# A change to a kernel

A Trainium2 kernel in Tile. Each change is traced through the code before it is run; then its result is given, and at the end why.

## The inputs

From the reference program:

~~~python
kernel_name = 'mk_sandwich_d1_jaxref_r8_31ab17'
~~~

The reference program's inputs, by name, type and shape:

~~~text
L0_attn_x: float32 [8, 256, 256]
L0_attn_w_qkv: float32 [3072, 256]
L0_attn_w_o: float32 [256, 2048]
L0_attn_qn_g: float32 [128]
L0_attn_qn_b: float32 [128]
L0_attn_kn_g: float32 [128]
L0_attn_kn_b: float32 [128]
L0_ffn_gate_w: float32 [8, 256]
L0_ffn_w_gate: float32 [8, 256, 176]
L0_ffn_w_up: float32 [8, 256, 176]
L0_ffn_w_down: float32 [8, 176, 256]
L0_ffn_shgate_w: float32 [256]
L0_ffn_shw_gate: float32 [256, 352]
L0_ffn_shw_up: float32 [256, 352]
L0_ffn_shw_down: float32 [352, 256]
~~~

## The kernel

This version passes the check below.

~~~python
import math
from contextlib import ExitStack
import concourse.bass as bass
import concourse.tile as tile
from concourse import mybir
from concourse.masks import make_identity
from concourse._compat import with_exitstack
F32 = mybir.dt.float32
U32 = mybir.dt.uint32
I32 = mybir.dt.int32
BF16 = mybir.dt.bfloat16
AX = mybir.AxisListType
AF = mybir.ActivationFunctionType
ALU = mybir.AluOpType
PSUM = bass.MemoryType.PSUM
DRAM = bass.MemoryType.DRAM
P = 128
B, S, HID = 8, 256, 256
H, HKV, D = 16, 4, 128
REP = H // HKV
NT = S // P
NTILES = B * NT
KC = HID // P
ROPE_BASE = 1000000.0
EPS = 1e-5
E, TOPK, HE, HS = 8, 2, 176, 352
NSH = -(-HS // P)
NR = E + 1
TB = 256
EH = E * HE + HS
T = B * S
NB = T * TOPK // P + E - 1
LB = 4
NEG = -1.0e30
@with_exitstack
def block_kernel(
    ctx: ExitStack,
    tc: tile.TileContext,
    x,
    wqkvT,
    woT,
    qn_g,
    qn_b,
    kn_g,
    kn_b,
    gwT,
    wg,
    wu,
    wd,
    cos,
    ssin,
    sel,
    out,
):
    nc = tc.nc
    scale = 1.0 / math.sqrt(D)
    HD = D // 2
    const = ctx.enter_context(tc.tile_pool(name="const", bufs=1))
    wpool = ctx.enter_context(tc.tile_pool(name="wpool", bufs=1))
    dram = ctx.enter_context(tc.tile_pool(name="dram", bufs=1, space=DRAM))
    q4pool = ctx.enter_context(tc.tile_pool(name="q4pool", bufs=5))
    small = ctx.enter_context(tc.tile_pool(name="small", bufs=6))
    x_all = const.tile([P, NTILES, HID], F32, name="x_all")
    xfT = const.tile([P, KC, NTILES * P], F32, name="xfT")
    chosen = const.tile([P, NTILES, TOPK, E], F32, name="chosen")
    place = const.tile([P, NTILES, TOPK], F32, name="place")
    share = const.tile([P, NTILES, TOPK + 1], F32, name="share")
    wo_sb = wpool.tile([P, H, HID], F32, tag="wo", name="wo_sb")
    gw_sb = const.tile([P, KC, NR], F32, name="gw_sb")
    sgu_sb = const.tile([P, KC, 2, HS], F32, name="sgu_sb")
    sd_sb = const.tile([P, NSH, HID], F32, name="sd_sb")
    xf_rows = dram.tile([T, HID], F32, name="xf_rows")
    ys = dram.tile([NB * P, HID], F32, name="ys")
    member = const.tile([P, P], F32, name="member")
    cg = {s: const.tile([P, NT, D], F32, name=f"cg_{s}") for s in "qk"}
    sg = {s: const.tile([P, NT, D], F32, name=f"sg_{s}") for s in "qk"}
    bb = {s: const.tile([P, NT, D], F32, name=f"bb_{s}") for s in "qk"}
    def load_x(b):
        nc.sync.dma_start(
            out=x_all[:, b * NT : (b + 1) * NT, :],
            in_=x[b].rearrange("(t p) d -> p t d", p=P),
        )
    w_all = wpool.tile([P, 6, KC, 512], F32, tag="w", name="w_qkv")
    def load_w(g):
        nc.sync.dma_start(
            out=w_all[:, g],
            in_=wqkvT[:, g * 512 : (g + 1) * 512].rearrange("(c p) o -> p c o", p=P),
        )
        return w_all[:, g]
    groups = [4, 5, 0, 1, 2, 3]
    load_x(0)
    w_qkv = {4: load_w(4)}
    sh = ctx.enter_context(tc.tile_pool(name="sh", bufs=2))
    scratch = sh.tile([P, NSH * TB // D, D], F32, tag="hT", name="scratch")
    cos_sb, sin_sb = scratch[:, 0:NT], scratch[:, NT : 2 * NT]
    gb = {}
    for s, ga, ba in (("k", kn_g, kn_b), ("q", qn_g, qn_b)):
        for n, a in (("g", ga), ("b", ba)):
            gb[s, n] = sh.tile([P, 1, D], F32, tag=f"{n}_{s}", name=f"{n}_{s}", bufs=1)
            nc.sync.dma_start(out=gb[s, n][:, 0, :], in_=a.partition_broadcast(P))
        if s == "k":
            nc.sync.dma_start(out=cos_sb, in_=cos.rearrange("(t p) d -> p t d", p=P))
            nc.sync.dma_start(out=sin_sb, in_=ssin.rearrange("(t p) d -> p t d", p=P))
    for g in groups[1:]:
        w_qkv[g] = load_w(g)
        if g == 0:
            load_x(1)
    for b in range(2, B):
        load_x(b)
    nc.sync.dma_start(out=wo_sb, in_=woT.rearrange("(h p) o -> p h o", p=P))
    nc.sync.dma_start(out=gw_sb, in_=gwT.rearrange("(c p) e -> p c e", p=P))
    for j, w in enumerate((wg, wu)):
        nc.sync.dma_start(
            out=sgu_sb[:, :, j, :], in_=w[:, E * HE :].rearrange("(c p) h -> p c h", p=P)
        )
    nc.sync.dma_start(
        out=sd_sb[:, : HS // P, :],
        in_=wd[E * HE : E * HE + HS // P * P, :].rearrange("(c p) d -> p c d", p=P),
    )
    nc.sync.dma_start(out=sd_sb[: HS % P, HS // P, :], in_=wd[E * HE + HS // P * P :, :])
    ident = const.tile([P, P], F32, name="ident")
    make_identity(nc, ident)
    nhalf = const.tile([P, REP], F32, name="nhalf")
    nc.gpsimd.memset(nhalf, -0.5)
    identb = const.tile([P, P], BF16, name="identb")
    mask = const.tile([P, REP, P], BF16, name="mask")
    nc.gpsimd.memset(mask, 0.0)
    nc.gpsimd.affine_select(
        out=mask,
        in_=mask,
        compare_op=ALU.is_ge,
        fill=NEG,
        base=0,
        pattern=[[0, REP], [-1, P]],
        channel_multiplier=1,
    )
    iota_e = const.tile([P, E], F32, name="iota_e")
    nc.gpsimd.iota(
        iota_e, pattern=[[1, E]], base=0, channel_multiplier=0,
        allow_small_or_imprecise_dtypes=True,
    )
    before = const.tile([P, P], BF16, name="before")
    nc.gpsimd.memset(before, 1.0)
    nc.gpsimd.affine_select(
        out=before, in_=before, compare_op=ALU.is_gt, fill=0.0, base=0,
        pattern=[[1, P]], channel_multiplier=-1,
    )
    ones = const.tile([P, P], BF16, name="ones")
    nc.gpsimd.memset(ones, 1.0)
    count = const.tile([P, E], BF16, name="count")
    nc.gpsimd.memset(count, 0.0)
    first = const.tile([P, E], F32, name="first")
    nc.gpsimd.iota(
        first, pattern=[[T, E]], base=0, channel_multiplier=0,
        allow_small_or_imprecise_dtypes=True,
    )
    number = const.tile([P, NTILES], F32, name="number")
    nc.gpsimd.iota(
        number, pattern=[[P, NTILES]], base=0, channel_multiplier=1,
        allow_small_or_imprecise_dtypes=True,
    )
    nc.gpsimd.memset(member, 0.0)
    iota_p = const.tile([P, P], F32, name="iota_p")
    nc.gpsimd.iota(
        iota_p, pattern=[[1, P]], base=0, channel_multiplier=0,
        allow_small_or_imprecise_dtypes=True,
    )
    sqs = []
    for j in range(2):
        sq = const.tile([P, REP, D + 4], F32, name=f"sq_{j}")
        nc.gpsimd.memset(sq[:, :, D : D + 1], EPS)
        sqs.append(sq)
    def tables(s):
        g_b = gb[s, "g"].to_broadcast([P, NT, D])
        o_b = gb[s, "b"].to_broadcast([P, NT, D])
        so = sh.tile([P, NT, D], F32, tag="sl", name=f"so_{s}")
        nc.vector.tensor_mul(cg[s], cos_sb, g_b)
        nc.vector.tensor_mul(bb[s], cos_sb, o_b)
        for lo, hi in ((0, HD), (HD, 0)):
            a, z = slice(lo, lo + HD), slice(hi, hi + HD)
            nc.vector.tensor_mul(sg[s][:, :, a], sin_sb[:, :, a], g_b[:, :, z])
            nc.vector.tensor_mul(so[:, :, a], sin_sb[:, :, a], o_b[:, :, z])
        nc.vector.tensor_add(bb[s], bb[s], so)
        if s == "q":
            for tab in (cg[s], sg[s], bb[s]):
                nc.vector.tensor_scalar_mul(tab, tab, scale)
    def centre(g):
        heads = w_qkv[g].rearrange("p c (h d) -> p (c h) d", d=D)
        wm = small.tile([P, KC * REP], F32, tag="wm", name=f"wm_{g}")
        nc.vector.tensor_reduce(out=wm, in_=heads, axis=AX.X, op=ALU.add)
        nc.vector.tensor_scalar_mul(wm, wm, 1.0 / D)
        nc.vector.tensor_tensor(
            out=heads, in0=heads,
            in1=wm[:, :, None].to_broadcast([P, KC * REP, D]), op=ALU.subtract,
        )
    stats = {}
    def norm_stats(src, name):
        st = small.tile([P, 6], F32, tag="st", name=f"st_{name}")
        mv = small.tile([P, 2], F32, tag="mv", name=f"mv_{name}")
        nc.vector.bn_stats(st, src)
        nc.vector.bn_aggr(mv, st)
        rstd = small.tile([P, 1], F32, tag="rstd", name=f"rstd_{name}")
        nc.vector.tensor_scalar_add(mv[:, 1:2], mv[:, 1:2], EPS)
        nc.gpsimd.tensor_tensor(rstd, mv[:, 1:2], nhalf[:, 0:1], ALU.pow)
        stats[name] = mv[:, 0:1], rstd
    def norm_apply(dst, src, name):
        mean, rstd = stats.pop(name)
        nc.vector.tensor_scalar(dst, src, mean, rstd, ALU.subtract, ALU.mult)
    ps_mm = ctx.enter_context(tc.tile_pool(name="ps_mm", bufs=2, space=PSUM))
    ps_tr = ctx.enter_context(tc.tile_pool(name="ps_tr", bufs=2, space=PSUM))
    ps_sc = ctx.enter_context(tc.tile_pool(name="ps_sc", bufs=2, space=PSUM))
    ps_av = ctx.enter_context(tc.tile_pool(name="ps_av", bufs=1, space=PSUM))
    ps_o = ctx.enter_context(tc.tile_pool(name="ps_o", bufs=1, space=PSUM))
    shared = {}
    def hidden_units(tb, hT, c):
        m = min(P, HS - c * P)
        ts = slice(tb * TB, (tb + 1) * TB)
        pg = ps_mm.tile([P, TB], F32, tag="mm", name=f"g_{tb}_{c}")
        pool, tag = ((ps_av, "av"), (ps_o, "o"))[(tb * NSH + c) % 2]
        pu = pool.tile([P, TB], F32, tag=tag, name=f"u_{tb}_{c}")
        for j, ps in enumerate((pg, pu)):
            for k in range(KC):
                nc.tensor.matmul(
                    ps[:m, :],
                    lhsT=sgu_sb[:, k, j, c * P : c * P + m],
                    rhs=xfT[:, k, ts],
                    start=(k == 0),
                    stop=(k == KC - 1),
                )
        sl = sh.tile([P, TB], F32, tag="sl", name=f"sl_{tb}_{c}")
        nc.scalar.activation(sl[:m, :], pg[:m, :], AF.Silu)
        nc.vector.tensor_mul(hT[:m, c, :], sl[:m, :], pu[:m, :])
    def leave(tb, hT, j):
        i = tb * (TB // P) + j
        ps = ps_sc.tile([P, HID], F32, tag="sc", name=f"sd_{i}")
        for c in range(NSH):
            m = min(P, HS - c * P)
            nc.tensor.matmul(
                ps,
                lhsT=hT[:m, c, j * P : (j + 1) * P],
                rhs=sd_sb[:m, c, :],
                start=(c == 0),
                stop=(c == NSH - 1),
            )
        nc.scalar.activation(
            shared[i // 4][:, i % 4, :], ps, AF.Copy, scale=share[:, i, TOPK : TOPK + 1]
        )
    def shared_steps():
        steps = []
        hT = {}
        def begin(tb):
            hT[tb] = sh.tile([P, NSH, TB], F32, tag="hT", name=f"hT_{tb}")
            if tb % 2 == 0:
                shared[tb // 2] = q4pool.tile([P, 4, HID], F32, tag="q4", name="q4")
        for tb in range(T // TB + 1):
            for c in range(NSH):
                if tb < T // TB:
                    if c == 0:
                        steps.append(lambda tb=tb: (begin(tb), hidden_units(tb, hT[tb], 0)))
                    else:
                        steps.append(lambda tb=tb, c=c: hidden_units(tb, hT[tb], c))
                if c < TB // P and tb > 0:
                    steps.append(lambda tb=tb - 1, j=c: leave(tb, hT[tb], j))
        return steps
    todo = shared_steps()
    def fill(n):
        for f in todo[:n]:
            f()
        del todo[:n]
    with ExitStack() as actx:
        akv = actx.enter_context(tc.tile_pool(name="akv", bufs=2))
        aot = actx.enter_context(tc.tile_pool(name="aot", bufs=12))
        xw = actx.enter_context(tc.tile_pool(name="xw", bufs=2))
        rw = actx.enter_context(tc.tile_pool(name="rw", bufs=3))
        sw = actx.enter_context(tc.tile_pool(name="sw", bufs=3))
        projections = [(g, t) for g in groups for t in range(NT)]
        units = [(g, t, r) for g in range(HKV) for t, r in ((0, 0), (1, 0), (1, 2))]
        NS = len(units)
        assert NS == len(projections)
        seqs = [{"xnT": {}, "qT": {}, "oT": {}} for _ in range(B)]
        now = {}
        def prepare(b, t):
            i = b * NT + t
            norm_stats(x_all[:, i, :], f"x_{i}")
        def prepared(b, t):
            i = b * NT + t
            xn = xw.tile([P, HID], F32, tag="xn", name=f"xn_{i}")
            norm_apply(xn, x_all[:, i, :], f"x_{i}")
            now["xn", i] = xn
        def turn_x(b, t):
            i = b * NT + t
            xn = now.pop(("xn", i))
            tr = ps_tr.tile([P, KC, P], F32, tag="tr", name=f"tx_{i}")
            for c in range(KC):
                nc.tensor.transpose(tr[:, c, :], xn[:, c * P : (c + 1) * P], ident)
            xnT = xw.tile([P, KC, P], F32, tag="xnT", name=f"xnT_{i}", bufs=4)
            nc.vector.tensor_copy(xnT, tr)
            seqs[b]["xnT"][t] = xnT
        def multiply(b, j):
            g, t = projections[j]
            ps = ps_mm.tile([P, REP, D], F32, tag="mm", name=f"qkv_{b}_{j}")
            for c in range(KC):
                nc.tensor.matmul(
                    ps.rearrange("p h d -> p (h d)"),
                    lhsT=seqs[b]["xnT"][t][:, c, :],
                    rhs=w_qkv[g][:, c, :],
                    start=(c == 0),
                    stop=(c == KC - 1),
                )
            now["mm", b, j] = ps
        def square(b, j):
            g, t = projections[j]
            ps = now["mm", b, j]
            if g == 5:
                if t == 0:
                    seqs[b]["v"] = akv.tile([P, NT, HKV * D], F32, tag="v", name=f"v_{b}")
                nc.scalar.copy(seqs[b]["v"][:, t, :], ps.rearrange("p h d -> p (h d)"))
                return
            now["sq", b, j] = sqs[(b * NS + j) % len(sqs)]
            nc.scalar.activation(now["sq", b, j][:, :, :D], ps, AF.Square, scale=D**-0.5)
        def deviation(b, j):
            if projections[j][0] == 5:
                return
            ve = small.tile([P, REP], F32, tag="ves", name=f"ves_{b}_{j}")
            nc.vector.tensor_reduce(
                out=ve, in_=now.pop(("sq", b, j))[:, :, : D + 1], axis=AX.X, op=ALU.add
            )
            now["ve", b, j] = ve
        def power(b, j):
            if projections[j][0] == 5:
                return
            rstd = small.tile([P, REP], F32, tag="rstds", name=f"rstds_{b}_{j}")
            nc.gpsimd.tensor_tensor(rstd, now.pop(("ve", b, j)), nhalf, ALU.pow)
            now["rstd", b, j] = rstd
        def normalise(b, j):
            if projections[j][0] == 5:
                return
            ps, rstd = now.pop(("mm", b, j)), now.pop(("rstd", b, j))
            qn = rw.tile([P, REP, D], F32, tag="qn", name=f"qn_{b}_{j}", bufs=2)
            for h in range(REP):
                nc.scalar.activation(
                    qn[:, h, :], ps[:, h, :], AF.Copy, scale=rstd[:, h : h + 1]
                )
            now["qn", b, j] = qn
        def which(j):
            g, t = projections[j]
            return "k" if g == 4 else "q", t
        def rope_cos(b, j):
            if projections[j][0] == 5:
                return
            s, t = which(j)
            t1 = rw.tile([P, REP, D], F32, tag="t1", name=f"t1_{b}_{j}")
            nc.vector.tensor_mul(
                t1, now["qn", b, j], cg[s][:, t : t + 1, :].to_broadcast([P, REP, D])
            )
            now["t1", b, j] = t1
        def rope_sin(b, j):
            if projections[j][0] == 5:
                return
            s, t = which(j)
            qn = now.pop(("qn", b, j))
            t2 = rw.tile([P, REP, D], F32, tag="t2", name=f"t2_{b}_{j}", bufs=2)
            for lo, hi in ((0, HD), (HD, 0)):
                nc.gpsimd.tensor_tensor(
                    t2[:, :, lo : lo + HD],
                    qn[:, :, hi : hi + HD],
                    sg[s][:, t : t + 1, lo : lo + HD].to_broadcast([P, REP, HD]),
                    ALU.mult,
                )
            now["t2", b, j] = t2
        def rope_offset(b, j):
            if projections[j][0] == 5:
                return
            s, t = which(j)
            t2 = now["t2", b, j]
            nc.gpsimd.tensor_tensor(
                t2, t2, bb[s][:, t : t + 1, :].to_broadcast([P, REP, D]), ALU.add
            )
        def rope_sum(b, j):
            if projections[j][0] == 5:
                return
            t1 = now["t1", b, j]
            nc.vector.tensor_add(t1, t1, now.pop(("t2", b, j)))
        def turn_heads(b, j):
            g, t = projections[j]
            if g == 5:
                return
            if t == 0:
                if g == 4:
                    seqs[b]["kT"] = akv.tile([P, HKV, S], F32, tag="kT", name=f"kT_{b}")
                else:
                    seqs[b]["qT"][g] = q4pool.tile([P, REP, S], F32, tag="q4", name="q4")
            dst = seqs[b]["kT"] if g == 4 else seqs[b]["qT"][g]
            tr = ps_tr.tile([P, REP, P], F32, tag="tr", name=f"tq_{b}_{j}")
            t1 = now.pop(("t1", b, j))
            for h in range(REP):
                nc.tensor.transpose(tr[:, h, :], t1[:, h, :], ident)
            nc.scalar.copy(dst[:, :, t * P : (t + 1) * P], tr)
        def shape(u):
            return (REP, P) if units[u][1] == 0 else (2, 2 * P)
        def score(b, u):
            g, t, r0 = units[u]
            nh, w = shape(u)
            sc = ps_sc.tile([P, nh, w], F32, tag="sc", name=f"sc_{b}_{u}")
            def product(h, k, **flags):
                nc.tensor.matmul(
                    sc[:, h, k * P : (k + 1) * P],
                    lhsT=seqs[b]["qT"][g][:, r0 + h, t * P : (t + 1) * P],
                    rhs=seqs[b]["kT"][:, g, k * P : (k + 1) * P],
                    **flags,
                )
            if t == 1:
                for h in range(nh):
                    product(h, 0, start=True, stop=True)
            nc.tensor.matmul(
                sc[:, :, w - P :], lhsT=identb, rhs=mask[:, :nh, :], start=True, stop=False
            )
            for h in range(nh):
                product(h, t, start=False, stop=(h == nh - 1))
            now["sc", b, u] = sc
        def maximum(b, u):
            nh, w = shape(u)
            nm = small.tile([P, nh], F32, tag="nmx", name=f"nmx_{b}_{u}")
            nc.vector.tensor_reduce(
                out=nm, in_=now["sc", b, u], axis=AX.X, op=ALU.max, negate=True
            )
            now["nm", b, u] = nm
        def exponential(b, u):
            nh, w = shape(u)
            sc, nm = now.pop(("sc", b, u)), now.pop(("nm", b, u))
            ex = sw.tile([P, nh, w], F32, tag="ex", name=f"ex_{b}_{u}")
            rs = small.tile([P, nh], F32, tag="rs", name=f"rs_{b}_{u}")
            for h in range(nh):
                nc.scalar.activation(
                    ex[:, h, :], sc[:, h, :], AF.Exp,
                    bias=nm[:, h : h + 1], accum_out=rs[:, h : h + 1],
                )
            now["ex", b, u], now["rs", b, u] = ex, rs
        def inverse(b, u):
            rr = small.tile([P, shape(u)[0]], F32, tag="rr", name=f"rr_{b}_{u}")
            nc.vector.reciprocal(rr, now.pop(("rs", b, u)))
            now["rr", b, u] = rr
        def weights(b, u):
            nh, w = shape(u)
            ex, rr = now["ex", b, u], now.pop(("rr", b, u))
            if nh == REP:
                nc.gpsimd.tensor_tensor(
                    ex, ex, rr[:, :, None].to_broadcast([P, nh, w]), ALU.mult
                )
            else:
                for h in range(nh):
                    nc.scalar.activation(
                        ex[:, h, :], ex[:, h, :], AF.Copy, scale=rr[:, h : h + 1]
                    )
        def turn_weights(b, u):
            t = units[u][1]
            ex = now.pop(("ex", b, u))
            tr = ps_tr.tile([P, 4, P], F32, tag="tr", name=f"tp_{b}_{u}")
            for c in range(4):
                h, k = (c, 0) if t == 0 else (c % 2, c // 2)
                nc.tensor.transpose(tr[:, c, :], ex[:, h, k * P : (k + 1) * P], ident)
            now["tp", b, u] = tr
        def copy_weights(b, u):
            pT = sw.tile([P, 4 * P], F32, tag="pT", name=f"pT_{b}_{u}", bufs=2)
            nc.vector.tensor_copy(pT, now.pop(("tp", b, u)).rearrange("p c q -> p (c q)"))
            now["pT", b, u] = pT
        def value(b, u):
            g, t, r0 = units[u]
            nh = shape(u)[0]
            if r0 == 0:
                seqs[b]["oT"][g, t] = aot.tile(
                    [P, REP, P], F32, tag="oT", name=f"oT_{b}_{g}_{t}"
                )
                now["av"] = ps_av.tile([P, REP, P], F32, tag="av", name=f"av_{b}_{u}")
            pT = now.pop(("pT", b, u))
            for k in range(t + 1):
                nc.tensor.matmul(
                    now["av"][:, r0 : r0 + nh, :].rearrange("p h q -> p (h q)"),
                    lhsT=seqs[b]["v"][:, k, g * D : (g + 1) * D],
                    rhs=pT[:, k * nh * P : (k + 1) * nh * P],
                    start=(k == 0),
                    stop=(k == t),
                )
        def copy_value(b, u):
            g, t, r0 = units[u]
            if r0 + shape(u)[0] == REP:
                nc.scalar.copy(seqs[b]["oT"][g, t], now["av"])
        def output(b, i):
            t, h = divmod(i, H)
            if h == 0:
                pool, tag = (ps_o, "o") if b + 1 < B else (ps_mm, "mm")
                now["o", b, t] = pool.tile([P, HID], F32, tag=tag, name=f"o_{b}_{t}")
            nc.tensor.matmul(
                now["o", b, t],
                lhsT=seqs[b]["oT"][h // REP, t][:, h % REP, :],
                rhs=wo_sb[:, h, :],
                start=(h == 0),
                stop=(h == H - 1),
            )
        def residual(b, t):
            norm_stats(now["o", b, t], f"o_{b * NT + t}")
        def residual_sum(b, t):
            i = b * NT + t
            y = xw.tile([P, HID], F32, tag="y", name=f"y_{i}")
            norm_apply(y, now.pop(("o", b, t)), f"o_{i}")
            nc.gpsimd.tensor_tensor(x_all[:, i, :], x_all[:, i, :], y, ALU.add)
        def inner(b, t):
            i = b * NT + t
            norm_stats(x_all[:, i, :], f"f_{i}")
        def inner_rows(b, t):
            i = b * NT + t
            xf = xw.tile([P, HID], F32, tag="xf", name=f"xf_{i}")
            norm_apply(xf, x_all[:, i, :], f"f_{i}")
            nc.sync.dma_start(out=xf_rows[i * P : (i + 1) * P, :], in_=xf)
            now["xf", i] = xf
        def turn_inner(b, t):
            i = b * NT + t
            xf = now.pop(("xf", i))
            tr = ps_tr.tile([P, KC, P], F32, tag="tr", name=f"tf_{i}")
            for c in range(KC):
                nc.tensor.transpose(tr[:, c, :], xf[:, c * P : (c + 1) * P], ident)
            nc.scalar.copy(xfT[:, :, i * P : (i + 1) * P], tr)
        def route(b, t):
            i = b * NT + t
            ps = ps_tr.tile([P, NR], F32, tag="tr", name=f"r_{i}")
            for c in range(KC):
                nc.tensor.matmul(
                    ps,
                    lhsT=xfT[:, c, i * P : (i + 1) * P],
                    rhs=gw_sb[:, c, :],
                    start=(c == 0),
                    stop=(c == KC - 1),
                )
            now["r", i] = ps
            m8 = small.tile([P, 8], F32, tag="m8", name=f"m8_{i}")
            nc.vector.max(m8, ps[:, :E])
            i8 = small.tile([P, 8], U32, tag="i8", name=f"i8_{i}")
            nc.vector.max_index(i8, m8, ps[:, :E])
            f8 = small.tile([P, TOPK], F32, tag="f8", name=f"f8_{i}")
            nc.vector.tensor_copy(f8, i8[:, :TOPK])
            nc.vector.tensor_tensor(
                out=chosen[:, i], in0=iota_e[:, None, :].to_broadcast([P, TOPK, E]),
                in1=f8[:, :, None].to_broadcast([P, TOPK, E]), op=ALU.is_equal,
            )
            ch = small.tile([P, E], BF16, tag="ch", name=f"ch_{i}")
            nc.vector.tensor_add(ch, chosen[:, i, 0], chosen[:, i, 1])
            now["ch", i] = ch
            dd = small.tile([P, 2], F32, tag="dd", name=f"dd_{i}")
            nc.vector.tensor_sub(dd[:, 0:1], m8[:, 1:2], m8[:, 0:1])
            nc.vector.tensor_scalar(dd[:, 1:2], ps[:, E:], -1.0, 88.0, ALU.mult, ALU.min)
            ex = small.tile([P, 2], F32, tag="exr", name=f"exr_{i}")
            nc.scalar.activation(ex, dd, AF.Exp)
            now["exr", i] = ex
        def rank(b, t):
            i = b * NT + t
            ch = now.pop(("ch", i))
            ps = ps_tr.tile([P, E], F32, tag="tr", name=f"rank_{i}")
            nc.tensor.matmul(ps, lhsT=before, rhs=ch, start=True, stop=False)
            nc.tensor.matmul(ps, lhsT=ones, rhs=count, start=False, stop=True)
            at = small.tile([P, E], F32, tag="at", name=f"at_{i}")
            nc.vector.tensor_add(at, ps, first)
            nc.vector.tensor_add(count, count, ch)
            pk = small.tile([P, TOPK, E], F32, tag="pk", name=f"pk_{i}")
            nc.vector.tensor_tensor(
                out=pk, in0=chosen[:, i], in1=at[:, None, :].to_broadcast([P, TOPK, E]),
                op=ALU.mult,
            )
            nc.vector.tensor_reduce(out=place[:, i], in_=pk, axis=AX.X, op=ALU.add)
            pu = small.tile([P, TOPK], U32, tag="pu", name=f"pu_{i}")
            nc.vector.tensor_copy(pu, place[:, i])
            pr = small.tile([P, 2, TOPK], U32, tag="pr", name=f"pr_{i}")
            nc.vector.tensor_scalar(pr[:, 0], pu, 7, None, ALU.logical_shift_right)
            nc.vector.tensor_scalar(pr[:, 1], pu, P - 1, None, ALU.bitwise_and)
            rc = small.tile([P, 2, TOPK], F32, tag="rc", name=f"rc_{i}")
            nc.vector.tensor_copy(rc, pr)
            hot = xw.tile([P, TOPK, 2, P], F32, tag="hot", name=f"hot_{i}", bufs=1)
            for k in range(TOPK):
                nc.vector.tensor_scalar(
                    hot[:, k, 0], iota_p, rc[:, 0, k : k + 1], None, ALU.is_equal
                )
                nc.vector.tensor_scalar(
                    hot[:, k, 1], iota_p, rc[:, 1, k : k + 1], number[:, i : i + 1],
                    ALU.is_equal, ALU.mult,
                )
            now["hot", i] = hot
            ex = now.pop(("exr", i))
            sm = small.tile([P, 2], F32, tag="smr", name=f"smr_{i}")
            nc.vector.tensor_scalar_add(sm, ex, 1.0)
            nc.vector.reciprocal(share[:, i, 0::2], sm)
            nc.vector.tensor_mul(share[:, i, 1:2], share[:, i, 0:1], ex[:, 0:1])
        def enter(b, t):
            i = b * NT + t
            hot = now.pop(("hot", i))
            ps = ps_tr.tile([P, P], F32, tag="tr", name=f"in_{i}")
            for k in range(TOPK):
                nc.tensor.matmul(
                    ps, lhsT=hot[:, k, 0], rhs=hot[:, k, 1],
                    start=(k == 0), stop=(k == TOPK - 1),
                )
            nc.vector.tensor_add(member, member, ps)
        LAG = 7
        OUT = LAG + NS
        OUTPUTS = [3, 3, 3, 3, 4, 0] * NT
        def each(f, k, n=NS):
            if 0 <= k < B * n:
                f(*divmod(k, n))
        def ends(s, steps):
            for t in range(NT):
                for f, late in steps:
                    b, i = divmod(s - OUT - NS // NT * t - late, NS)
                    if 0 <= b < B and i == 0:
                        f(b, t)
        def begins(s, steps):
            for f, t, place in steps:
                b, i = divmod(s, NS)
                if i == place and b + 1 < B:
                    f(b + 1, t)
        tables_at = {0: "k", 3: "q"}
        with tc.manual_schedule():
            for t in range(NT):
                prepare(0, t)
                prepared(0, t)
            for t in range(NT):
                turn_x(0, t)
            nc.vector.tensor_copy(identb, ident)
            centre(4)
            for s in range(B * NS + OUT + 5):
                if s in tables_at:
                    tables(tables_at[s])
                if s + 1 < NS and projections[s + 1][1] == 0 and projections[s + 1][0] < 4:
                    centre(projections[s + 1][0])
                u, j = s - LAG, s
                each(normalise, j - 1)
                each(rope_sum, j - 2)
                each(turn_weights, u - 2)
                each(copy_weights, u - 2)
                each(copy_value, u - 3)
                each(inverse, u - 1)
                each(weights, u - 1)
                each(score, u)
                each(maximum, u)
                each(rope_cos, j - 1)
                each(rope_sin, j - 1)
                each(multiply, j)
                each(square, j)
                each(turn_heads, j - 2)
                if s >= OUT + (B - 1) * NS:
                    fill(1 if s < OUT + B * NS else 2)
                ends(s, [(residual, 5), (inner, 6)])
                begins(s, [(prepare, 0, 2), (prepare, 1, 5), (turn_x, 0, 6), (turn_x, 1, 7)])
                ends(s, [(turn_inner, 7), (route, 8), (rank, 9), (enter, 10)])
                each(rope_offset, j - 1)
                each(deviation, j)
                each(power, j)
                ends(s, [(residual_sum, 5), (inner_rows, 6)])
                begins(s, [(prepared, 0, 2), (prepared, 1, 5)])
                each(exponential, u)
                for b, i in [divmod(s - OUT, NS)]:
                    if 0 <= b < B:
                        for o in range(OUTPUTS[i]):
                            output(b, sum(OUTPUTS[:i]) + o)
                each(value, u - 2)
                if s == B * NS:
                    wgu_sb = wpool.tile([P, KC, E * 2 * HE], F32, tag="w", name="wgu_sb")
                    for j, w in enumerate((wg, wu)):
                        for c in range(KC):
                            nc.sync.dma_start(
                                out=wgu_sb[:, c, :].rearrange("p (e g h) -> p e g h", g=2, h=HE)[
                                    :, :, j, :
                                ],
                                in_=w[c * P : (c + 1) * P, : E * HE].rearrange(
                                    "p (e h) -> p e h", h=HE
                                ),
                            )
        wd_sb = wpool.tile([P, KC, E * HID], F32, tag="wo", name="wd_sb")
        nc.gpsimd.memset(wd_sb[:, 1, :], 0.0)
        rows_d = wd[: E * HE, :].rearrange("(e h) d -> h e d", h=HE)
        nc.sync.dma_start(
            out=wd_sb[:, 0, :].rearrange("p (e d) -> p e d", d=HID), in_=rows_d[:P]
        )
        nc.sync.dma_start(
            out=wd_sb[: HE - P, 1, :].rearrange("p (e d) -> p e d", d=HID), in_=rows_d[P:]
        )
    fw = ctx.enter_context(tc.tile_pool(name="fw", bufs=3))
    fc = ctx.enter_context(tc.tile_pool(name="fc", bufs=1))
    blocks = fc.tile([P, NB], F32, name="blocks")
    nc.gpsimd.iota(
        blocks, pattern=[[1, NB]], base=0, channel_multiplier=0,
        allow_small_or_imprecise_dtypes=True,
    )
    part = fc.tile([P, 1], F32, name="part")
    nc.gpsimd.iota(
        part, pattern=[[0, 1]], base=0, channel_multiplier=1,
        allow_small_or_imprecise_dtypes=True,
    )
    steps = fc.tile([P, T // P], F32, name="steps")
    nc.gpsimd.iota(
        steps, pattern=[[P, T // P]], base=0, channel_multiplier=0,
        allow_small_or_imprecise_dtypes=True,
    )
    upto = fc.tile([P, E, E], F32, name="upto")
    nc.gpsimd.memset(upto, 1.0)
    nc.gpsimd.affine_select(
        out=upto, in_=upto, compare_op=ALU.is_ge, fill=0.0, base=0,
        pattern=[[1, E], [-1, E]], channel_multiplier=0,
    )
    hs = []
    for j in range(2):
        h = fc.tile([P, KC * P], F32, name=f"h_{j}")
        nc.gpsimd.memset(h, 0.0)
        hs.append(h)
    load = {}
    def table():
        pn = ps_tr.tile([P, E], F32, tag="tr", name="total")
        nc.tensor.matmul(pn, lhsT=ones, rhs=count, start=True, stop=True)
        n = fc.tile([P, E], F32, name="n")
        nc.vector.tensor_copy(n, pn)
        more = fc.tile([P, E, T // P], F32, name="more")
        nc.vector.tensor_tensor(
            out=more, in0=n[:, :, None].to_broadcast([P, E, T // P]),
            in1=steps[:, None, :].to_broadcast([P, E, T // P]), op=ALU.is_gt,
        )
        nb = fc.tile([P, E], F32, name="nb")
        nc.vector.tensor_reduce(out=nb, in_=more, axis=AX.X, op=ALU.add)
        pre = fc.tile([P, E, E], F32, name="pre")
        nc.vector.tensor_tensor(
            out=pre, in0=upto, in1=nb[:, None, :].to_broadcast([P, E, E]), op=ALU.mult
        )
        end = fc.tile([P, E], F32, name="end")
        nc.vector.tensor_reduce(out=end, in_=pre, axis=AX.X, op=ALU.add)
        past = fc.tile([P, NB, E], F32, name="past")
        nc.vector.tensor_tensor(
            out=past, in0=blocks[:, :, None].to_broadcast([P, NB, E]),
            in1=end[:, None, :].to_broadcast([P, NB, E]), op=ALU.is_ge,
        )
        less = fc.tile([P, E], F32, name="less")
        nc.vector.tensor_scalar(less, nb, -1.0, float(T // P), ALU.mult, ALU.add)
        rows = fc.tile([P, NB, E], F32, name="rows")
        nc.vector.tensor_tensor(
            out=rows, in0=past, in1=less[:, None, :].to_broadcast([P, NB, E]), op=ALU.mult
        )
        row = fc.tile([P, NB], F32, name="row")
        nc.vector.tensor_reduce(out=row, in_=rows, axis=AX.X, op=ALU.add)
        nc.vector.tensor_add(row, row, blocks)
        pick = fc.tile([P, NB], F32, name="pick")
        nc.vector.tensor_scalar(pick, row, part, None, ALU.is_equal)
        load["pick"] = pick
        load["past"], load["nb"], load["end"] = past, nb, end
    def sources():
        ps = ps_tr.tile([P, NB], F32, tag="tr", name="whose")
        nc.tensor.matmul(ps, lhsT=member, rhs=load["pick"], start=True, stop=True)
        src = fc.tile([P, NB], U32, name="src")
        nc.vector.tensor_copy(src, ps)
        load["src"] = src
    def places():
        past, nb, end = load["past"], load["nb"], load["end"]
        eb = fc.tile([1, NB], F32, name="eb")
        nc.vector.tensor_reduce(out=eb, in_=past[:1], axis=AX.X, op=ALU.add)
        nc.vector.tensor_scalar_min(eb, eb, E - 1.0)
        offs = fc.tile([1, 2, NB + LB], I32, name="offs")
        nc.vector.memset(offs, 0)
        for k, w in enumerate((2 * HE, HID)):
            nc.vector.tensor_scalar_mul(offs[:, k, :NB], eb, float(w))
        nc.vector.tensor_sub(end, end, nb)
        nc.vector.scalar_tensor_tensor(end, end, float(P), first, ALU.mult, ALU.subtract)
        nc.vector.tensor_tensor(
            out=chosen.rearrange("p i k e -> p (i k) e"),
            in0=chosen.rearrange("p i k e -> p (i k) e"),
            in1=end[:, None, :].to_broadcast([P, NTILES * TOPK, E]), op=ALU.mult,
        )
        back = fc.tile([P, NTILES, TOPK], F32, name="back")
        nc.vector.tensor_reduce(out=back, in_=chosen, axis=AX.X, op=ALU.add)
        got = fc.tile([P, NTILES * TOPK], U32, name="got")
        nc.vector.tensor_add(
            got, back.rearrange("p i k -> p (i k)"), place.rearrange("p i k -> p (i k)")
        )
        load["offs"], load["got"] = offs, got
    state = {}
    def fetch(b):
        x_b = fw.tile([P, HID], F32, tag="xb", name=f"xb_{b}", bufs=5)
        nc.gpsimd.indirect_dma_start(
            out=x_b, out_offset=None, in_=xf_rows,
            in_offset=bass.IndirectOffsetOnAxis(ap=load["src"][:, b : b + 1], axis=0),
        )
        state["x", b] = x_b
    def turn_block(b):
        tr = ps_tr.tile([P, KC, P], F32, tag="tr", name=f"xt_{b}")
        x_b = state.pop(("x", b))
        for c in range(KC):
            nc.tensor.transpose(tr[:, c, :], x_b[:, c * P : (c + 1) * P], ident)
        xT = fw.tile([P, KC, P], F32, tag="xT", name=f"xT_{b}")
        nc.vector.tensor_copy(xT, tr)
        state["xT", b] = xT
    def open_block(b):
        if b % LB == 0:
            for k, w in enumerate((2 * HE, HID)):
                _, state["at", k] = nc.values_load_multi_w_load_instructions(
                    load["offs"][:, k, b : b + LB],
                    engines=[mybir.EngineType.PE], min_val=0, max_val=(E - 1) * w,
                    skip_runtime_bounds_check_because="an expert's number, at most 7, times w",
                )
        xT = state.pop(("xT", b))
        gu = ps_mm.tile([P, 2 * HE], F32, tag="mm", name=f"gu_{b}")
        off = state["at", 0][b % LB]
        for c in range(KC):
            nc.tensor.matmul(
                gu, lhsT=xT[:, c, :], rhs=wgu_sb[:, c, bass.ds(off, 2 * HE)],
                start=(c == 0), stop=(c == KC - 1),
            )
        sl = fw.tile([P, HE], F32, tag="slb", name=f"slb_{b}")
        nc.scalar.activation(sl, gu[:, :HE], AF.Silu)
        h = hs[b % 2]
        nc.vector.tensor_mul(h[:, :HE], sl, gu[:, HE:])
        state["h", b] = h
        state["doff", b] = state["at", 1][b % LB]
    def turn_hidden(b):
        tr = ps_tr.tile([P, KC, P], F32, tag="tr", name=f"ht_{b}")
        h = state.pop(("h", b))
        for c in range(KC):
            nc.tensor.transpose(tr[:, c, :], h[:, c * P : (c + 1) * P], ident)
        hT = fw.tile([P, KC, P], F32, tag="hTb", name=f"hTb_{b}")
        nc.scalar.copy(hT, tr)
        state["hT", b] = hT
    def close_block(b):
        hT = state.pop(("hT", b))
        py = ps_sc.tile([P, HID], F32, tag="sc", name=f"py_{b}")
        off = state.pop(("doff", b))
        for c in range(KC):
            nc.tensor.matmul(
                py, lhsT=hT[:, c, :], rhs=wd_sb[:, c, bass.ds(off, HID)],
                start=(c == 0), stop=(c == KC - 1),
            )
        y = fw.tile([P, HID], F32, tag="yb", name=f"yb_{b}")
        nc.vector.tensor_copy(y, py)
        nc.sync.dma_start(out=ys[b * P : (b + 1) * P, :], in_=y)
    def collect(i):
        for k in range(TOPK):
            y = fw.tile([P, HID], F32, tag=f"got{k}", name=f"got{k}_{i}", bufs=4)
            j = i * TOPK + k
            nc.gpsimd.indirect_dma_start(
                out=y, out_offset=None, in_=ys,
                in_offset=bass.IndirectOffsetOnAxis(ap=load["got"][:, j : j + 1], axis=0),
            )
            state["y", k, i] = y
    def combine(i):
        y = fw.tile([P, HID], F32, tag="yo", name=f"yo_{i}", bufs=4)
        nc.vector.scalar_tensor_tensor(
            y, state.pop(("y", 0, i)), share[:, i, 0:1], shared[i // 4][:, i % 4, :],
            ALU.mult, ALU.add,
        )
        nc.vector.scalar_tensor_tensor(
            y, state.pop(("y", 1, i)), share[:, i, 1:2], y, ALU.mult, ALU.add
        )
        norm_stats(y, f"d_{i}")
        state["yo", i] = y
    def leave_tile(i):
        y = state.pop(("yo", i))
        norm_apply(y, y, f"d_{i}")
        nc.vector.tensor_add(y, y, x_all[:, i, :])
        nc.sync.dma_start(out=out[i * P : (i + 1) * P, :], in_=y)
    with tc.manual_schedule():
        table()
        fill(4)
        sources()
        AHEAD = 4
        for b in range(AHEAD):
            fetch(b)
        places()
        fill(len(todo))
        for s in range(NB + 3):
            if s + AHEAD < NB:
                fetch(s + AHEAD)
            if s < NB:
                turn_block(s)
            if 0 <= s - 1 < NB:
                open_block(s - 1)
            if 0 <= s - 3:
                close_block(s - 3)
            if 0 <= s - 2 < NB:
                turn_hidden(s - 2)
        for i in range(3):
            collect(i)
        for i in range(NTILES + 1):
            if i < NTILES:
                combine(i)
            if i + 3 < NTILES:
                collect(i + 3)
            if i > 0:
                leave_tile(i - 1)
def kernel(**inputs):
    import numpy as np
    import concourse.bacc as bacc
    from concourse.bass_utils import run_bass_kernel_spmd as run
    a = {k.removeprefix("L0_"): np.asarray(v) for k, v in inputs.items()}
    def joined(parts, axis):
        return np.concatenate(parts, axis=axis)
    inv_freq = (1.0 / ROPE_BASE ** (np.arange(0, D, 2, dtype=np.float32) / np.float32(D)))
    freqs = np.outer(np.arange(S, dtype=np.float32), inv_freq.astype(np.float32))
    cos, sin = (f(freqs).astype(np.float32) for f in (np.cos, np.sin))
    owner = np.minimum(np.arange(EH) // HE, E)
    arrays = {
        "x": a["attn_x"],
        "wqkvT": a["attn_w_qkv"].T,
        "woT": a["attn_w_o"].T,
        "qn_g": a["attn_qn_g"],
        "qn_b": a["attn_qn_b"],
        "kn_g": a["attn_kn_g"],
        "kn_b": a["attn_kn_b"],
        "gwT": joined([a["ffn_gate_w"], a["ffn_shgate_w"][None, :]], 0).T,
        "wg": joined([*a["ffn_w_gate"], a["ffn_shw_gate"]], 1),
        "wu": joined([*a["ffn_w_up"], a["ffn_shw_up"]], 1),
        "wd": joined([*a["ffn_w_down"], a["ffn_shw_down"]], 0),
        "cos": joined([cos, cos], 1),
        "ssin": joined([-sin, sin], 1),
        "sel": (owner[None, :] == np.arange(NR)[:, None]).astype(np.float32),
    }
    arrays = {f"in_{k}": np.ascontiguousarray(v) for k, v in arrays.items()}
    nc = bacc.Bacc("TRN2", target_bir_lowering=False, num_devices=1)
    args = [
        nc.dram_tensor(k, v.shape, mybir.dt.from_np(v.dtype), kind="ExternalInput").ap()
        for k, v in arrays.items()
    ]
    args.append(nc.dram_tensor("out_0", (B * S, HID), F32, kind="ExternalOutput").ap())
    with tile.TileContext(nc) as tc:
        block_kernel(tc, *args)
    r = run(nc, [arrays], core_ids=[0])
    return r.results[0]["out_0"].reshape(B, S, HID)
~~~

## The check

Each version is built for the chip and then run in the instruction-level simulator with its race detector on. The run must end, and the outputs must be finite and agree with the reference within bounds. A version can fail by a data race, a semaphore race, a deadlock, NaN or inf, wrong values, a read of memory that it has not written, or a refusal by the build. The simulator fills memory that was never written with NaN and refuses most reads of bytes that still belong to an earlier tile. Tile gives a tile its slot at its first write; tiles of one tag take their slots in the order in which the code first writes them, while other ready work may be reordered; a deadlock over slots is found when the kernel is built.

## Change 1, to the kernel above

~~~diff
--- before.py
+++ after.py
@@ -62,15 +62,13 @@
     small = ctx.enter_context(tc.tile_pool(name="small", bufs=6))
     x_all = const.tile([P, NTILES, HID], F32, name="x_all")
     xfT = const.tile([P, KC, NTILES * P], F32, name="xfT")
-    chosen = const.tile([P, NTILES, TOPK, E], F32, name="chosen")
-    place = const.tile([P, NTILES, TOPK], F32, name="place")
     share = const.tile([P, NTILES, TOPK + 1], F32, name="share")
     wo_sb = wpool.tile([P, H, HID], F32, tag="wo", name="wo_sb")
     gw_sb = const.tile([P, KC, NR], F32, name="gw_sb")
     sgu_sb = const.tile([P, KC, 2, HS], F32, name="sgu_sb")
     sd_sb = const.tile([P, NSH, HID], F32, name="sd_sb")
     xf_rows = dram.tile([T, HID], F32, name="xf_rows")
-    ys = dram.tile([NB * P, HID], F32, name="ys")
+    ys = dram.tile([TOPK * T + P, HID], F32, name="ys")
     member = const.tile([P, P], F32, name="member")
     cg = {s: const.tile([P, NT, D], F32, name=f"cg_{s}") for s in "qk"}
     sg = {s: const.tile([P, NT, D], F32, name=f"sg_{s}") for s in "qk"}
@@ -154,9 +152,9 @@
         first, pattern=[[T, E]], base=0, channel_multiplier=0,
         allow_small_or_imprecise_dtypes=True,
     )
-    number = const.tile([P, NTILES], F32, name="number")
+    number = const.tile([P, NTILES, TOPK], F32, name="number")
     nc.gpsimd.iota(
-        number, pattern=[[P, NTILES]], base=0, channel_multiplier=1,
+        number, pattern=[[P, NTILES], [T, TOPK]], base=1, channel_multiplier=1,
         allow_small_or_imprecise_dtypes=True,
     )
     nc.gpsimd.memset(member, 0.0)
@@ -538,12 +536,14 @@
             nc.vector.max_index(i8, m8, ps[:, :E])
             f8 = small.tile([P, TOPK], F32, tag="f8", name=f"f8_{i}")
             nc.vector.tensor_copy(f8, i8[:, :TOPK])
+            chosen = small.tile([P, TOPK, E], F32, tag="chosen", name=f"chosen_{i}")
+            now["chosen", i] = chosen
             nc.vector.tensor_tensor(
-                out=chosen[:, i], in0=iota_e[:, None, :].to_broadcast([P, TOPK, E]),
+                out=chosen, in0=iota_e[:, None, :].to_broadcast([P, TOPK, E]),
                 in1=f8[:, :, None].to_broadcast([P, TOPK, E]), op=ALU.is_equal,
             )
             ch = small.tile([P, E], BF16, tag="ch", name=f"ch_{i}")
-            nc.vector.tensor_add(ch, chosen[:, i, 0], chosen[:, i, 1])
+            nc.vector.tensor_add(ch, chosen[:, 0], chosen[:, 1])
             now["ch", i] = ch
             dd = small.tile([P, 2], F32, tag="dd", name=f"dd_{i}")
             nc.vector.tensor_sub(dd[:, 0:1], m8[:, 1:2], m8[:, 0:1])
@@ -562,12 +562,13 @@
             nc.vector.tensor_add(count, count, ch)
             pk = small.tile([P, TOPK, E], F32, tag="pk", name=f"pk_{i}")
             nc.vector.tensor_tensor(
-                out=pk, in0=chosen[:, i], in1=at[:, None, :].to_broadcast([P, TOPK, E]),
+                out=pk, in0=now.pop(("chosen", i)), in1=at[:, None, :].to_broadcast([P, TOPK, E]),
                 op=ALU.mult,
             )
-            nc.vector.tensor_reduce(out=place[:, i], in_=pk, axis=AX.X, op=ALU.add)
+            place = small.tile([P, TOPK], F32, tag="place", name=f"place_{i}")
+            nc.vector.tensor_reduce(out=place, in_=pk, axis=AX.X, op=ALU.add)
             pu = small.tile([P, TOPK], U32, tag="pu", name=f"pu_{i}")
-            nc.vector.tensor_copy(pu, place[:, i])
+            nc.vector.tensor_copy(pu, place)
             pr = small.tile([P, 2, TOPK], U32, tag="pr", name=f"pr_{i}")
             nc.vector.tensor_scalar(pr[:, 0], pu, 7, None, ALU.logical_shift_right)
             nc.vector.tensor_scalar(pr[:, 1], pu, P - 1, None, ALU.bitwise_and)
@@ -579,7 +580,7 @@
                     hot[:, k, 0], iota_p, rc[:, 0, k : k + 1], None, ALU.is_equal
                 )
                 nc.vector.tensor_scalar(
-                    hot[:, k, 1], iota_p, rc[:, 1, k : k + 1], number[:, i : i + 1],
+                    hot[:, k, 1], iota_p, rc[:, 1, k : k + 1], number[:, i, k : k + 1],
                     ALU.is_equal, ALU.mult,
                 )
             now["hot", i] = hot
@@ -644,8 +645,8 @@
                 each(multiply, j)
                 each(square, j)
                 each(turn_heads, j - 2)
-                if s >= OUT + (B - 1) * NS:
-                    fill(1 if s < OUT + B * NS else 2)
+                if s >= OUT + B * NS - 2:
+                    fill(2)
                 ends(s, [(residual, 5), (inner, 6)])
                 begins(s, [(prepare, 0, 2), (prepare, 1, 5), (turn_x, 0, 6), (turn_x, 1, 7)])
                 ends(s, [(turn_inner, 7), (route, 8), (rank, 9), (enter, 10)])
@@ -693,6 +694,11 @@
         part, pattern=[[0, 1]], base=0, channel_multiplier=1,
         allow_small_or_imprecise_dtypes=True,
     )
+    nowhere = fc.tile([P, 1], F32, name="nowhere")
+    nc.gpsimd.iota(
+        nowhere, pattern=[[0, 1]], base=TOPK * T, channel_multiplier=1,
+        allow_small_or_imprecise_dtypes=True,
+    )
     steps = fc.tile([P, T // P], F32, name="steps")
     nc.gpsimd.iota(
         steps, pattern=[[P, T // P]], base=0, channel_multiplier=0,
@@ -745,36 +751,30 @@
         pick = fc.tile([P, NB], F32, name="pick")
         nc.vector.tensor_scalar(pick, row, part, None, ALU.is_equal)
         load["pick"] = pick
-        load["past"], load["nb"], load["end"] = past, nb, end
+        load["past"] = past
     def sources():
         ps = ps_tr.tile([P, NB], F32, tag="tr", name="whose")
         nc.tensor.matmul(ps, lhsT=member, rhs=load["pick"], start=True, stop=True)
+        at = fc.tile([P, NB], F32, name="at")
+        nc.vector.tensor_scalar(at, ps, -1.0, 0.0, ALU.add, ALU.max)
+        far = fc.tile([P, NB], F32, name="far")
+        nc.vector.tensor_scalar(far, ps, float(T), -float(T), ALU.is_gt, ALU.mult)
         src = fc.tile([P, NB], U32, name="src")
-        nc.vector.tensor_copy(src, ps)
-        load["src"] = src
-    def places():
-        past, nb, end = load["past"], load["nb"], load["end"]
+        nc.vector.tensor_add(src, at, far)
+        none = fc.tile([P, NB], F32, name="none")
+        nc.vector.tensor_scalar(none, ps, 0.0, nowhere, ALU.is_equal, ALU.mult)
+        dst = fc.tile([P, NB], U32, name="dst")
+        nc.vector.tensor_add(dst, at, none)
+        load["src"], load["dst"] = src, dst
+    def owners():
         eb = fc.tile([1, NB], F32, name="eb")
-        nc.vector.tensor_reduce(out=eb, in_=past[:1], axis=AX.X, op=ALU.add)
+        nc.vector.tensor_reduce(out=eb, in_=load["past"][:1], axis=AX.X, op=ALU.add)
         nc.vector.tensor_scalar_min(eb, eb, E - 1.0)
         offs = fc.tile([1, 2, NB + LB], I32, name="offs")
         nc.vector.memset(offs, 0)
         for k, w in enumerate((2 * HE, HID)):
             nc.vector.tensor_scalar_mul(offs[:, k, :NB], eb, float(w))
-        nc.vector.tensor_sub(end, end, nb)
-        nc.vector.scalar_tensor_tensor(end, end, float(P), first, ALU.mult, ALU.subtract)
-        nc.vector.tensor_tensor(
-            out=chosen.rearrange("p i k e -> p (i k) e"),
-            in0=chosen.rearrange("p i k e -> p (i k) e"),
-            in1=end[:, None, :].to_broadcast([P, NTILES * TOPK, E]), op=ALU.mult,
-        )
-        back = fc.tile([P, NTILES, TOPK], F32, name="back")
-        nc.vector.tensor_reduce(out=back, in_=chosen, axis=AX.X, op=ALU.add)
-        got = fc.tile([P, NTILES * TOPK], U32, name="got")
-        nc.vector.tensor_add(
-            got, back.rearrange("p i k -> p (i k)"), place.rearrange("p i k -> p (i k)")
-        )
-        load["offs"], load["got"] = offs, got
+        load["offs"] = offs
     state = {}
     def fetch(b):
         x_b = fw.tile([P, HID], F32, tag="xb", name=f"xb_{b}", bufs=5)
@@ -832,30 +832,36 @@
             )
         y = fw.tile([P, HID], F32, tag="yb", name=f"yb_{b}")
         nc.vector.tensor_copy(y, py)
-        nc.sync.dma_start(out=ys[b * P : (b + 1) * P, :], in_=y)
+        nc.gpsimd.indirect_dma_start(
+            out=ys, out_offset=bass.IndirectOffsetOnAxis(ap=load["dst"][:, b : b + 1], axis=0),
+            in_=y, in_offset=None,
+        )
     def collect(i):
-        for k in range(TOPK):
-            y = fw.tile([P, HID], F32, tag=f"got{k}", name=f"got{k}_{i}", bufs=4)
-            j = i * TOPK + k
-            nc.gpsimd.indirect_dma_start(
-                out=y, out_offset=None, in_=ys,
-                in_offset=bass.IndirectOffsetOnAxis(ap=load["got"][:, j : j + 1], axis=0),
-            )
-            state["y", k, i] = y
+        y = fw.tile([P, TOPK, HID], F32, tag="got", name=f"got_{i}", bufs=4)
+        nc.sync.dma_start(
+            out=y, in_=ys[: TOPK * T, :].rearrange("(k i p) d -> i p k d", k=TOPK, p=P)[i]
+        )
+        state["y", i] = y
     def combine(i):
         y = fw.tile([P, HID], F32, tag="yo", name=f"yo_{i}", bufs=4)
+        got = state.pop(("y", i))
         nc.vector.scalar_tensor_tensor(
-            y, state.pop(("y", 0, i)), share[:, i, 0:1], shared[i // 4][:, i % 4, :],
+            y, got[:, 0, :], share[:, i, 0:1], shared[i // 4][:, i % 4, :],
             ALU.mult, ALU.add,
         )
         nc.vector.scalar_tensor_tensor(
-            y, state.pop(("y", 1, i)), share[:, i, 1:2], y, ALU.mult, ALU.add
+            y, got[:, 1, :], share[:, i, 1:2], y, ALU.mult, ALU.add
         )
         norm_stats(y, f"d_{i}")
-        state["yo", i] = y
+        mean, rstd = stats[f"d_{i}"]
+        nb = small.tile([P, 1], F32, tag="nb", name=f"nb_{i}")
+        nc.gpsimd.tensor_tensor(nb, mean, rstd, ALU.mult)
+        nc.gpsimd.tensor_scalar(nb, nb, -1.0, None, ALU.mult)
+        state["yo", i] = y, nb
     def leave_tile(i):
-        y = state.pop(("yo", i))
-        norm_apply(y, y, f"d_{i}")
+        y, nb = state.pop(("yo", i))
+        _, rstd = stats.pop(f"d_{i}")
+        nc.scalar.activation(y, y, AF.Identity, bias=nb, scale=rstd)
         nc.vector.tensor_add(y, y, x_all[:, i, :])
         nc.sync.dma_start(out=out[i * P : (i + 1) * P, :], in_=y)
     with tc.manual_schedule():
@@ -865,8 +871,7 @@
         AHEAD = 4
         for b in range(AHEAD):
             fetch(b)
-        places()
-        fill(len(todo))
+        owners()
         for s in range(NB + 3):
             if s + AHEAD < NB:
                 fetch(s + AHEAD)
@@ -887,6 +892,7 @@
                 collect(i + 3)
             if i > 0:
                 leave_tile(i - 1)
+            fill(2)
 def kernel(**inputs):
     import numpy as np
     import concourse.bacc as bacc
~~~

### Trace

1. The hunks, in order.
- `chosen`, `place` leave `const`; `ys` becomes `[TOPK*T+P, HID]` = 4224 rows.
- `number` becomes `[P,16,2]` with value `1 + p + 128*i + 2048*k`.
- `route` and `rank` use per-tile `small` tiles, tags "chosen" and "place"; `hot[:, k, 1]` takes `number[:, i, k:k+1]`.
- The attention-loop `fill` becomes `fill(2)` for `s >= OUT + B*NS - 2`.
- New `nowhere` = 4096 + p; `sources` builds `src` and `dst`; `places` shrinks to `owners`.
- `close_block` scatters into `ys` by `dst`; `collect` is a plain DMA, tag "got".
- `combine` and `leave_tile` normalise through `nb` and an `AF.Identity` activation.
- `fill(len(todo))` is removed; `fill(2)` is added at the end of each trip of the combine loop.

2. Constants. NS = 4*3 = 12, equal to `len(projections)` = 6*2. OUT = 7+12 = 19, B*NS = 96. The loop runs s = 0..119. NB = 2048*2/128 + 7 = 39. NSH = 3, `T // TB` = 8, `TB // P` = 2.

3. The list `todo`. For tb = 0: H(0,0), H(0,1), H(0,2), indices 0 to 2. For tb = 1..7: H(tb,0), L(tb-1,0), H(tb,1), L(tb-1,1), H(tb,2), starting at index 3+5(tb-1). For tb = 8: L(7,0), L(7,1). The total is 3+35+2 = 40. H(tb,0) sits at index 5tb-2 for tb >= 1. L(tb,0) sits at 5tb+4 and L(tb,1) at 5tb+6 for tb <= 6; for tb = 7 they sit at 38 and 39. `leave(tb, j)` writes `shared[i//4][:, i%4, :]` with i = 2tb+j. `begin(tb)` creates `shared[tb//2]` for even tb, so at indices 0, 8, 18, 28.

4. How much is filled before the combine loop? In the passing version, s = 103..114 gave 12 and s = 115..119 gave 10; `fill(4)` made 26 and `fill(len(todo))` traced the rest. In the new version the condition is s >= 113: seven trips of 2 give 14 (indices 0..13), and `fill(4)` after `table()` gives 18 (indices 0..17). The block loop holds no `fill`. So L(0,*) at 4 and 6, L(1,*) at 9 and 11, and L(2,*) at 14 and 16 are traced: tiles 0..5.

5. Does each `combine(i)` come after its `leave`? `fill(2)` closes each trip, so `combine(i)` is traced with 18+2i steps done, that is indices up to 17+2i.
- i = 0..5: written before the loop.
- i = 6: needs index 19, done up to 29. i = 7: needs 21, done up to 31.
- i = 8: `shared[2]` made at 18, needs 24, done up to 33. i = 9: needs 26.
- i = 10, 11: need 29 and 31, done up to 37 and 39.
- i = 12..15: `shared[3]` made at 28; need 34, 36, 38, 39; all 40 are done after trip 10.
No key is missing and every slice is written before it is read.

6. Do the early `hidden_units` read `xfT` in time? `turn_inner(b,t)` runs at s = 19+6t+7+12b. For b = 7 that is 110 and 116; `enter(7,1)` falls at 119. H(tb,*) reads the tokens of sequence tb, and inside the loop only tb <= 2 is reached (index 13 is H(3,0), so tb <= 3 after correction), turned by s = 68. Later tb come after the loop.

7. Slots in attention. The first fill now comes at 113 instead of 103. "q4" has 5 slots; `shared[0]` at s = 113 and `shared[1]` at s = 117 are taken after the last `score`, at u = 95, s = 102, so all qT tiles are free. At most four `shared` tiles are live. Tag "mm": `output(7, ·)` for t = 1 runs at s = 109..113; within s = 113 `fill` precedes the last `output`, so `pg` takes the second slot, whose holder `o_7_0` was read by `residual_sum` at s = 19+5+84 = 108. Each `pg` is freed by its own Silu, so H(0,0) and H(0,1) pass through one free slot in turn while `o_7_1` is held to s = 114. The passing version had this overlap at every s from 109 to 114, and here each `pg` release depends only on instructions traced before the next one. In the combine loop "mm", "av", "o", "sc", "sl" and "hT" have no other users. `hT[tb]` with 2 slots: H(tb+2,0) at 5tb+8 follows L(tb,1) at 5tb+6.

8. `number` and `member`. Codes run from 1 to 4096, exact in fp32. Each (token, k) owns one cell, row `place >> 7`, column `place & 127`; the two choices are different experts, so cells differ. `chosen` is written in `route` and popped in `rank` one step later, within 6 slots.

9. `sources`. Code c = 1+token+2048k. `at` = max(c-1, 0). `far` = -2048 where c > 2048: k = 0, token 2047 gives c = 2048, not far, `src` = 2047; k = 1, token 0 gives c = 2049, `src` = 0. `dst` = token+2048k <= 4095. An empty cell gives c = 0, `src` = 0, `dst` = 4096+p <= 4223, inside `ys`. Each instruction has at most one PSUM tensor input, and `nowhere` is written by its iota first.

10. Unused blocks. With b >= the total of `nb`, `past` is all ones and row = b + 128 - total >= 128, so `pick` is zero and the whole column goes to `nowhere`. Within used blocks each row is picked once.

11. The scatter. The Trainium skill, "DMA: Bandwidth & Descriptors", states that indices must be unique within one indirect scatter, and that indirect DMAs are issued from GpSimd. Within a column, real entries are distinct codes and empty ones are 4096+p, so all 128 are distinct. Different blocks do write the same dump rows 4096+p. All name `out=ys`, a pool tile whose write-after-write and read-after-write dependencies Tile tracks, so the scatters and the later `collect` are ordered by waits on the full access pattern. How the builder sizes an indirect destination is not in the printed lines.

12. Does `collect` read unwritten rows? It reads `ys[:4096]` as row k*2048 + i*128 + p. Every token has two choices, each placed in a block below the total, which is at most 32+7 = 39, so all 4096 rows are written. `got[:, 0]` is the top choice and pairs with `share[:, i, 0:1]`. With tied logits the Trainium skill does not say what `max_index` returns; random inputs make that unlikely. Slots: `collect(0..2)`, then `combine(i)` before `collect(i+3)`, at most 3 or 4 live of 4.

13. Final norm. `nb` = -mean*rstd on GpSimd from SBUF operands, [P,1], same partitions. The activation computes rstd*y + nb = (y-mean)*rstd. The Trainium skill, "ScalarE: Activation LUTs", allows per-partition scale and bias, and lists identity among the filler functions of every set. `stats` is read in `combine` and popped in `leave_tile` one trip later; "mv", "rstd", "nb" have 6 slots.

14. Space. "got" is 4 × 2 KiB, the same as the two old tags at 4 × 1 KiB each. `chosen`, `place`, `back`, `got` leave; the new tiles are at most a few hundred bytes each. Growth is small or negative.

15. Weighing. No fault follows from the printed lines. The riskiest new access is the scatter into `ys` with shared dump rows, kept unique by `none` and ordered through the tile; next is the late `leave`, closed by the counts in step 5. The forecast is a pass.

Verdict before the run: it passes the check (chance of passing: 77 in 100).

### Result

The version passed the check.

## Why change 1 passed

A near version failed with a data race:

~~~text
RaceCondition: Single-core race (core 0)
WRITE(ys_77) without proper synchronization with prior op WRITE(ys_77) that updates DMASW2_49 to 160, but this WRITE only waited on DMASW2_49 >= 144. Both are SDMA packets (numbered per (queue, engine) ring, over the whole run, in the order their producers registered them): prior is packet #74 on SWDGE queue 0 (qPoolDynamic) engine 4; current is packet #75 on SWDGE queue 0 (qPoolDynamic) engine 4: same ring (engine 4), but no packet from #74 up to (not including) #75 carries DMB or WB, and a bit on the later packet itself orders nothing before it. Remedy: DMB or WB on the earlier packet (or on [cut]
[cut]
~~~

From that version to this one (the hunks that bear on the fault; 3 others are left out):

~~~diff
--- before.py
+++ after.py
@@ -822,17 +822,4 @@
         nc.scalar.copy(hT, tr)
         state["hT", b] = hT
-    outs = []
-    apart_sb = fc.tile([P, 1], F32, name="apart_sb")
-    def apart(ins):
-        for o in outs:
-            tc.declare_no_dep(ins.ins, o.ins, reason="rows of different tokens")
-        outs.append(ins)
-    def later(ins):
-        for o in outs:
-            tc.add_manual_dep(
-                ins.ins, o.ins.name,
-                mybir.DependencyInfo(mybir.DependencyClass.Sync, mybir.DependencyReason.DATA),
-                reason="rows of ys",
-            )
     def close_block(b):
         hT = state.pop(("hT", b))
@@ -846,32 +833,34 @@
         y = fw.tile([P, HID], F32, tag="yb", name=f"yb_{b}")
         nc.vector.tensor_copy(y, py)
-        nc.gpsimd.memset(apart_sb, 0.0)
-        ins = nc.gpsimd.indirect_dma_start(
+        nc.gpsimd.indirect_dma_start(
             out=ys, out_offset=bass.IndirectOffsetOnAxis(ap=load["dst"][:, b : b + 1], axis=0),
             in_=y, in_offset=None,
         )
-        apart(ins)
     def collect(i):
         y = fw.tile([P, TOPK, HID], F32, tag="got", name=f"got_{i}", bufs=4)
-        ins = nc.sync.dma_start(
-            out=y,
-            in_=ys[: TOPK * T, :].rearrange("(k i p) d -> i p k d", k=TOPK, p=P)[i],
-        )
-        later(ins)
+        nc.sync.dma_start(
+            out=y, in_=ys[: TOPK * T, :].rearrange("(k i p) d -> i p k d", k=TOPK, p=P)[i]
+        )
         state["y", i] = y
     def combine(i):
         y = fw.tile([P, HID], F32, tag="yo", name=f"yo_{i}", bufs=4)
+        got = state.pop(("y", i))
         nc.vector.scalar_tensor_tensor(
-            y, state["y", i][:, 0, :], share[:, i, 0:1], shared[i // 4][:, i % 4, :],
+            y, got[:, 0, :], share[:, i, 0:1], shared[i // 4][:, i % 4, :],
             ALU.mult, ALU.add,
         )
         nc.vector.scalar_tensor_tensor(
-            y, state.pop(("y", i))[:, 1, :], share[:, i, 1:2], y, ALU.mult, ALU.add
+            y, got[:, 1, :], share[:, i, 1:2], y, ALU.mult, ALU.add
         )
         norm_stats(y, f"d_{i}")
-        state["yo", i] = y
+        mean, rstd = stats[f"d_{i}"]
+        nb = small.tile([P, 1], F32, tag="nb", name=f"nb_{i}")
+        nc.gpsimd.tensor_tensor(nb, mean, rstd, ALU.mult)
+        nc.gpsimd.tensor_scalar(nb, nb, -1.0, None, ALU.mult)
+        state["yo", i] = y, nb
     def leave_tile(i):
-        y = state.pop(("yo", i))
-        norm_apply(y, y, f"d_{i}")
+        y, nb = state.pop(("yo", i))
+        _, rstd = stats.pop(f"d_{i}")
+        nc.scalar.activation(y, y, AF.Identity, bias=nb, scale=rstd)
         nc.vector.tensor_add(y, y, x_all[:, i, :])
         nc.sync.dma_start(out=out[i * P : (i + 1) * P, :], in_=y)
~~~

The exposed place is the scatter in `close_block`. Real rows are `dst` = token + 2048k, each owned by one block. Every empty cell goes to `nowhere` = 4096 + p, so different blocks write the same rows of `ys`. The plain `indirect_dma_start(out=ys, ...)` leaves Tile's dependencies on the pool tile in force, so each scatter waits for the earlier ones and `collect` waits for all.

The near version removed the edges between scatters in `apart`, with `tc.declare_no_dep(..., reason="rows of different tokens")`. That reason fails for rows 4096 to 4223. Its message shows two writes of `ys_77`: the earlier raises DMASW2_49 to 160, the later waited only for 144, one increment of 16 short. They are packets #74 and #75 on one ring. The scatters are the only printed writers of `ys`, so the pair is two blocks' scatters, and by `dst` the only rows that two blocks share are the dump rows; the printed part of the message names no rows.

The rule comes from the Trainium skill, "DMA: Bandwidth & Descriptors", and the message agrees: a later descriptor on the same engine and queue may land before an earlier write, and the completion semaphore is the ordering a kernel author has (the message also names a DMB or WB bit on the earlier packet). The original kernel was protected by disjoint slices, `ys[b * P : (b + 1) * P, :]`. `collect` reads only `ys[: TOPK * T, :]`, so a race confined to dump rows would likely not reach the output on a chip (not run).

The trace in hindsight. Step 11 decided it: it saw that blocks share rows 4096+p and that Tile's tracking of `ys` orders the scatters. It rested on unprinted builder behaviour for an indirect destination; the pass, set beside the near version's race, settles that for the simulator only.

Step 7 is false in "had this overlap at every s from 109 to 114": in the earlier kernel those trips ran `todo` indices 6 to 11, and only 7, 8 and 10 (s = 110, 111, 113) allocate `pg`; 6, 9 and 11 are `leave`. It is also wrong that `shared[0]` and `shared[1]` are taken at s = 113 and 117: those are the `tile()` calls, and the slots come at the first writes, index 4 (s = 115) and index 14 (the `fill(4)` after `table()`), later still than the last `score`. Its slot argument stands, and the build found no deadlock.

Step 12 guessed that tied logits are unlikely; the run covers only these inputs.

To carry over. When an indirect scatter sends empty entries to fixed dump rows, check whether separate DMAs share those rows, and that no `declare_no_dep` removes the completion wait between them; issuing them on one queue does not order their writes.
